# A change to a kernel

A Trainium2 kernel in raw Bass. Each change is traced through the code before it is run; then its result is given, and at the end why.

## The inputs

From the reference program:

~~~python
kernel_name = 'mk_macaron_d1_jaxref_r8_8792a2'
~~~

The reference program's inputs, by name, type and shape:

~~~text
L0_attn_hidden_states: float32 [8, 512, 128]
L0_attn_attention_mask: int32 [4, 512]
L0_attn_Wk: float32 [128, 128]
L0_attn_bk: float32 [128]
L0_attn_Wka: float32 [128, 128]
L0_attn_bka: float32 [128]
L0_attn_Wv: float32 [128, 128]
L0_attn_bv: float32 [128]
L0_attn_gamma: float32 [128]
L0_attn_beta: float32 [128]
L0_ffn_W_fc: float32 [512, 128]
L0_ffn_W_proj: float32 [128, 512]
~~~

## The kernel

This version passes the check below. Parts that the changes do not touch are left out, as marked.

~~~python
import math
from contextlib import ExitStack
import numpy as np
import concourse.bass as bass
from concourse import mybir
P = 128
F32 = mybir.dt.float32
F32R = mybir.dt.float32r
BF16 = mybir.dt.bfloat16
U8, U16, I32, FP8 = mybir.dt.uint8, mybir.dt.uint16, mybir.dt.int32, mybir.dt.float8e4
I32 = mybir.dt.int32
ALU = mybir.AluOpType
ACT = mybir.ActivationFunctionType
AXIS = mybir.AxisListType
LN_EPS = 1e-5
SPIKE_DECAY, SPIKE_THRESHOLD, SPIKE_STEPS = 0.9, 1.0, 5
FF_JOBS = [("first", b) for b in range(7)] + \
          [("second", 0)] + \
          [("first", 7)] + \
          [("second", b) for b in range(1, 8)]
ATT_STEP = [3, 4, 5, 7, 8, 9, 10, 11]
CONTRACT_ORDER = (0, 1, 2, 3)
DVE_SQUARES = [(0,), ()]
LAST_DVE_SQUARES = (1,)
POOL_SQUARES = [(0,), ()]
SIGN_ADDS = [4, 0]
POOL_SIGN_ADDS = [0, 2]
FP8_STEP = 2.0**-9
ATT_SETS = 3
class FeedForward:
    def __init__(self, i):
        self.layer, self.batch = FF_JOBS[i]
        self.index, self.lane, self.turn = i, i % 2, i // 2
        self.dve_squares = DVE_SQUARES[i in ATT_STEP] if i < len(FF_JOBS) - 2 else LAST_DVE_SQUARES
        self.pool_squares = [c for c in POOL_SQUARES[i in ATT_STEP] if c not in self.dve_squares]
        self.act_squares = [c for c in CONTRACT_ORDER if c not in self.dve_squares and c not in self.pool_squares]
        self.sign_adds = SIGN_ADDS[i in ATT_STEP]
        self.pool_sign_adds = POOL_SIGN_ADDS[i in ATT_STEP]
    def before(self, amount):
        return sum(amount(FeedForward(k)) for k in range(self.lane, self.index, 2))
def feed_forward(i):
    return [FeedForward(i)] if 0 <= i < len(FF_JOBS) else []
def attention(i):
    return [ATT_STEP.index(i)] if i in ATT_STEP else []
# ... lines 45 to 52 left out
def spike_levels():
    levels = []
    for k in range(1, SPIKE_STEPS + 1):
        low, high = (int(np.float32(v).view(np.uint32)) for v in (0.1, 2.0))
        while high - low > 1:
            mid = (low + high) // 2
            if spike_count(np.uint32(mid).view(np.float32)) >= k:
                high = mid
            else:
                low = mid
        levels.append(np.uint32(low).view(np.float32))
    return levels
def sign_form(level):
    ulp = 2.0 ** (int(np.floor(np.log2(level))) - 23)
    middle2 = 2 * int(float(level) / ulp) + 1
    for k in range(1, 4096):
        scale = 2**23 + k
        product = scale * middle2
        bias = float(np.float32(product * ulp * 2.0**-24))
        off = abs(int(bias / ulp * 2.0**24) - product)
        if off < 2**21:
            return scale * 2.0**-23, -bias
    raise ValueError("no scale separates the two")
# ... lines 76 to 80 left out
    half, middle = reach, 1.0
    for _ in range(50):
        middle = (1 + middle**2 * half**2 - half**4 / 8) ** 0.25
# ... lines 84 to 91 left out
    log_scale = -math.log(2) * 2.0**-23
    log_bias = math.log(2) * (127 - mu) + math.log(middle)
    return log_scale, log_bias, root, centre, c0 - centre**2
def macaron_kernel(nc, x, wk, bk, wka, bka, wv, bv, gamma, beta, w_fc, w_proj, out):
    NB, S, D = x.shape
    NT = S // P
    FF = w_fc.shape[0]
    NC = FF // P
    HALF = S // 2
    assert D == P and S == 512 and FF == 512
    assert sorted(FF_JOBS) == sorted((l, b) for l in ("first", "second") for b in range(NB))
    for b in range(NB):
        assert FF_JOBS.index(("first", b)) + 3 <= ATT_STEP[b] <= FF_JOBS.index(("second", b)) - 3
    KEY_SCALE = float(1.0 / np.sqrt(np.float32(D)))
    LEVELS = [sign_form(level) for level in spike_levels()]
    NL = len(LEVELS)
    LOG_SCALE, LOG_BIAS, ROOT, CENTRE, REST = inverse_form()
    RESIDUAL_STEP = 0.5 / SPIKE_STEPS
    WARM_UP, WARM_UP_TURN, WARM_UP_FIRST = 14, 8, 10
    STEPS = len(FF_JOBS) + 3
    FIRST_STEP = -3
    EPS_OF = {0: LN_EPS, 1: LN_EPS, "att": LN_EPS * LN_EPS / (1.0 + LN_EPS)}
    ATT_GAMMA_SCALE = 1.0 / math.sqrt(1.0 + LN_EPS)
    with ExitStack() as ctx:
        def sb(name, shape, dtype=F32):
            return ctx.enter_context(nc.sbuf_tensor(name, shape, dtype))
        def sem(name):
            return ctx.enter_context(nc.semaphore(name))
        def bank(name):
            return ctx.enter_context(nc.psum_tensor(name, [P, 512], F32))
        LANES = (0, 1)
        KINDS = (0, 1, "att")
        hidden = [bank(f"hidden{c}") for c in range(NC)]
        count_bank = hidden[NC - 1]
        work = [bank(f"work{l}") for l in LANES]
        att_work, att_value = bank("att_work"), bank("att_value")
        ident = sb("ident", [P, P])
        ident16 = sb("ident16", [P, P], BF16)
        ones = sb("ones", [P, S])
        minus_half = sb("minus_half", [P, NT])
# ... lines 132 to 137 left out
        proj_t = sb("proj_t", [P, NC, P])
# ... lines 139 to 144 left out
        x_of = {k: [sb(f"x_{k}_{b}", [P, NT, P]) for b in range(NB)] for k in ("first", "att", "second", "out")}
        NEXT = {"first": "att", "second": "out"}
# ... lines 147 to 155 left out
        square = [sb(f"square{l}", [P, NC, S]) for l in LANES]
        signs = [sb(f"signs{l}", [P, NL, S], U8) for l in LANES]
        sign_sum = [sb(f"sign_sum{l}", [P, S], U8) for l in LANES]
# ... lines 159 to 180 left out
        fc_hi_made, fc_ready, proj_ready = sem("fc_hi_made"), sem("fc_ready"), sem("proj_ready")
# ... lines 182 to 184 left out
        out_stored = sem("out_stored")
        def sems(name, kinds):
            return {k: sem(f"{name}_{k}") for k in kinds}
# ... lines 188 to 195 left out
        signs_made = sems("signs_made", LANES)
        sign_sum_made, pool_sum_made = sems("sign_sum_made", LANES), sems("pool_sum_made", LANES)
        x_made = sems("x_made", ("att", "second", "out"))
        key_mm, value_mm, att_mm = sem("key_mm"), sem("value_mm"), sem("att_mm")
        weight_made, sum_made, guess_made = sem("weight_made"), sem("sum_made"), sem("guess_made")
        weight_key_made, guess_sum_made = sem("weight_key_made"), sem("guess_sum_made")
        guess_share_made, off_square_made = sem("guess_share_made"), sem("off_square_made")
        near_share_made, share_key_made = sem("near_share_made"), sem("share_key_made")
        guess_consts_made = sem("guess_consts_made")
        pooled_made, attended_made, attended_turned = sem("pooled_made"), sem("attended_made"), sem("attended_turned")
        def flat(tile):
            return tile[:].rearrange("p t d -> p (t d)")
        def wait_relu(engine, j, c):
            engine.wait_ge(relu_made[j.lane], NC * j.turn + c + 1)
        def wait_dve_square(engine, j, c):
            engine.wait_ge(squares_dve[j.lane], j.before(lambda k: len(k.dve_squares)) + j.dve_squares.index(c) + 1)
        x_tiles = x.rearrange("b (t p) d -> b p t d", p=P)
        out_tiles = out.rearrange("b (t p) d -> b p t d", p=P)
        block = ctx.enter_context(nc.Block())
        @block.sync
        def _(sp):
            sp.dma_start(x_of["first"][0][:], x_tiles[0]).then_inc(x_loaded[0], 16)
            sp.dma_start(proj_raw[:], w_proj.rearrange("d (c f) -> d c f", f=P)).then_inc(proj_loaded, 16)
            sp.dma_start(x_of["first"][1][:], x_tiles[1]).then_inc(x_loaded[1], 16)
            for k, w in enumerate((wk, wv, wka)):
                sp.dma_start(att_raw[:, k, :], w).then_inc(att_loaded, 16)
            sp.dma_start(x_of["first"][2][:], x_tiles[2]).then_inc(x_loaded[2], 16)
            for k, v in enumerate((bk, bv, bka, gamma, beta)):
                sp.dma_start(vectors[:, k:k + 1], v.rearrange("(p a) -> p a", a=1)).then_inc(vectors_loaded, 16)
            for b in range(3, NB):
                sp.dma_start(x_of["first"][b][:], x_tiles[b]).then_inc(x_loaded[b], 16)
            for b in range(NB):
                sp.wait_ge(x_made["out"], b + 1)
                sp.dma_start(out_tiles[b], x_of["out"][b][:]).then_inc(out_stored, 16)
            sp.wait_ge(out_stored, 16 * NB)
        @block.gpsimd
        def _(pool):
            nc.gpsimd.memset(ident[:], 0.0).then_inc(zeros_made, 1)
# ... lines 234 to 249 left out
            def ff_normalise(j):
                normalise(j.lane, j.turn, x_of[j.layer][j.batch], by_dve=j.index == 0)
            def att_normalise(b):
                normalise("att", b, x_of["att"][b])
            def ff_squares(j):
                for c in j.pool_squares:
                    wait_relu(pool, j, c)
                    nc.gpsimd.tensor_tensor(square[j.lane][:, c, :], relu[j.lane][:, c, :], relu[j.lane][:, c, :],
                                            ALU.mult).then_inc(squares_pool[j.lane], 1)
            def ff_pool_sum(j, k):
                if k <= j.pool_sign_adds:
                    pool.wait_ge(signs_made[j.lane], NL * j.turn + k + 1)
                    so_far = signs[j.lane][:, 0, :]
                    if k > 1:
                        so_far = sign_sum[j.lane][:]
                        pool.wait_ge(pool_sum_made[j.lane], j.before(lambda other: other.pool_sign_adds) + k - 1)
                    elif j.turn:
                        pool.wait_ge(count_made[j.lane], j.turn)
                    nc.gpsimd.tensor_tensor(sign_sum[j.lane][:].bitcast(I32), so_far.bitcast(I32),
                                            signs[j.lane][:, k, :].bitcast(I32),
                                            ALU.add).then_inc(pool_sum_made[j.lane], 1)
            def att_guess_sum(b):
                pool.wait_ge(guess_made, b + 1)
                if b >= 2:
                    pool.wait_ge(share_key_made, b - 1)
                nc.gpsimd.tensor_tensor(guess_sum[b % 2][:], weight_sum[b % ATT_SETS][:], guess[b % 2][:],
                                        ALU.mult).then_inc(guess_sum_made, 1)
            def att_guess_share(b):
                pool.wait_ge(weight_key_made, b + 1)
                if b >= 2:
                    pool.wait_ge(near_share_made, b - 1)
                nc.gpsimd.tensor_tensor(guess_share[b % 2][:], weight_key[b % 2][:], guess[b % 2][:],
                                        ALU.mult).then_inc(guess_share_made, 1)
            for i in range(FIRST_STEP, STEPS):
                for j in feed_forward(i - 1):
                    ff_pool_sum(j, 1)
                for b in attention(i - 1):
                    att_guess_share(b)
                for j in feed_forward(i - 1):
                    ff_pool_sum(j, 2)
                for b in attention(i + 1):
                    att_normalise(b)
                for j in feed_forward(i + 2):
                    ff_normalise(j)
                for b in attention(i):
                    att_guess_sum(b)
                for j in feed_forward(i + 1):
                    ff_squares(j)
        @block.scalar
        def _(act):
            act.dma_start(fc_raw[:], w_fc.rearrange("(c p) d -> p c d", p=P)).then_inc(fc_loaded, 16)
# ... lines 301 to 303 left out
            def ff_relu(j, c):
                act.wait_ge(hidden_made[j.lane], NC * j.turn + c + 1)
                nc.scalar.activation(relu[j.lane][:, c, :], hidden[c][:], ACT.Relu).then_inc(relu_made[j.lane], 1)
            def ff_square(j, c):
                if c in j.act_squares:
                    wait_relu(act, j, c)
                    nc.scalar.activation(square[j.lane][:, c, :], relu[j.lane][:, c, :],
                                         ACT.Square).then_inc(squares_act[j.lane], 1)
            def ff_sign(j, k):
                if k == 0:
                    act.wait_ge(y_made[j.lane], j.turn + 1)
                if k == 0 and j.turn:
                    act.wait_ge(count_made[j.lane], j.turn)
                scale, bias = LEVELS[k]
                nc.scalar.activation(signs[j.lane][:, k, :], work[j.lane][:], ACT.Sign, bias=bias,
                                     scale=scale).then_inc(signs_made[j.lane], 1)
            def att_part_hi(b):
                act.wait_ge(turned["att"], b + 1)
                if b >= ATT_SETS:
                    act.wait_ge(value_mm, b - ATT_SETS + 1)
                nc.scalar.activation(att_hi[b % ATT_SETS][:], att_work[:], ACT.Copy).then_inc(hi_made["att"], 1)
# ... lines 325 to 333 left out
            def att_guess(b):
                act.wait_ge(sum_made, b + 1)
                if b == 0:
                    act.wait_ge(guess_consts_made, 2)
                if b >= 2:
                    act.wait_ge(guess_share_made, b - 1)
                nc.scalar.activation(guess[b % 2][:], weight_sum[b % ATT_SETS][:].bitcast(I32), ACT.Exp,
                                     bias=log_bias[:, 0:1], scale=LOG_SCALE).then_inc(guess_made, 1)
            def att_off_square(b):
                act.wait_ge(guess_sum_made, b + 1)
                if b >= 2:
                    act.wait_ge(near_share_made, b - 1)
                nc.scalar.activation(off_square[b % 2][:], guess_sum[b % 2][:], ACT.Square,
                                     bias=off_centre[:, 0:1]).then_inc(off_square_made, 1)
# ... lines 348 to 351 left out
            for i in range(FIRST_STEP, STEPS):
                for b in attention(i - 1):
                    att_guess(b)
                for j in feed_forward(i - 1):
                    ff_sign(j, 0)
                for b in attention(i):
                    att_part_hi(b)
                for j in feed_forward(i - 1):
                    ff_sign(j, 1)
                for j in feed_forward(i):
                    ff_relu(j, 0)
                for j in feed_forward(i - 1):
                    ff_sign(j, 2)
                for j in feed_forward(i):
                    ff_relu(j, 1)
                    ff_square(j, 0)
                for j in feed_forward(i - 1):
                    ff_sign(j, 3)
                for j in feed_forward(i):
                    ff_square(j, 1)
                for b in attention(i):
                    att_weight(b)
                for b in attention(i - 1):
                    att_off_square(b)
                for j in feed_forward(i):
                    ff_relu(j, 2)
                for j in feed_forward(i - 1):
                    ff_sign(j, 4)
                for j in feed_forward(i):
# ... lines 381 to 386 left out
        def _(dve):
# ... lines 388 to 408 left out
            def att_layer_norm(b):
                dve.wait_ge(x_made["att"], b + 1)
                layer_norm("att", b, x_of["att"][b])
            def first_normalise(j):
                dve.wait_ge(rstd_made[j.lane], 1)
                for t in range(NT):
                    nc.vector.tensor_scalar(normed[j.lane][:, t, :], x_of[j.layer][j.batch][:, t, :],
                                            neg_mean[j.lane][:, t:t + 1], rstd[j.lane][:, t:t + 1], ALU.add,
                                            ALU.mult).then_inc(normed_made[j.lane], 1)
            def ff_lo(j):
                dve.wait_ge(hi_made[j.lane], j.turn + 1)
                nc.vector.tensor_tensor(in_lo[j.lane][:], work[j.lane][:], in_hi[j.lane][:].bitcast(F32),
                                        ALU.subtract).then_inc(lo_made[j.lane], 1)
            def att_part_lo(b):
                dve.wait_ge(hi_made["att"], b + 1)
                nc.vector.tensor_tensor(att_lo[b % ATT_SETS][:], att_work[:], att_hi[b % ATT_SETS][:].bitcast(F32),
                                        ALU.subtract).then_inc(lo_made["att"], 1)
            def ff_dve_square(j, c):
                if c in j.dve_squares:
                    wait_relu(dve, j, c)
                    nc.vector.tensor_tensor(square[j.lane][:, c, :], relu[j.lane][:, c, :], relu[j.lane][:, c, :],
                                            ALU.mult).then_inc(squares_dve[j.lane], 1)
            def ff_sum_sign(j, k):
                if k <= j.sign_adds:
                    dve.wait_ge(signs_made[j.lane], NL * j.turn + k + 1)
                    so_far = signs[j.lane][:, 0, :]
                    if k > 1:
                        so_far = sign_sum[j.lane][:]
                        dve.wait_ge(sign_sum_made[j.lane], j.before(lambda other: other.sign_adds) + k - 1)
                    nc.vector.tensor_tensor(sign_sum[j.lane][:].bitcast(U16), so_far.bitcast(U16),
                                            signs[j.lane][:, k, :].bitcast(U16), ALU.add).then_inc(sign_sum_made[j.lane], 1)
            def ff_add(j):
                dve.wait_ge(count_made[j.lane], j.turn + 1)
                nc.vector.scalar_tensor_tensor(
                    flat(x_of[NEXT[j.layer]][j.batch]), count_bank[:], RESIDUAL_STEP / FP8_STEP,
                    flat(x_of[j.layer][j.batch]), ALU.mult, ALU.add).then_inc(x_made[NEXT[j.layer]], 1)
            def att_sum(b):
                dve.wait_ge(weight_made, b + 1)
                nc.vector.tensor_tensor_scan(weight_sum[b % ATT_SETS][:], ones[:], weight[b % ATT_SETS][:], 0.0,
                                             ALU.mult, ALU.add).then_inc(sum_made, 1)
            def att_weight_key(b):
                dve.wait_ge(key_mm, b + 1)
                if b >= 2:
                    dve.wait_ge(guess_share_made, b - 1)
                nc.vector.scalar_tensor_tensor(weight_key[b % 2][:], att_work[:], kv_bias[:, 0:1],
                                               weight[b % ATT_SETS][:], ALU.add,
                                               ALU.mult).then_inc(weight_key_made, 1)
            def att_near_share(b):
                dve.wait_ge(off_square_made, b + 1)
                dve.wait_ge(guess_share_made, b + 1)
                if b:
                    dve.wait_ge(share_key_made, b)
                nc.vector.scalar_tensor_tensor(near_share[:], off_square[b % 2][:], REST, guess_share[b % 2][:],
                                               ALU.add, ALU.mult).then_inc(near_share_made, 1)
            def att_share_key(b):
                dve.wait_ge(near_share_made, b + 1)
                if b:
                    dve.wait_ge(pooled_made, b)
                nc.vector.scalar_tensor_tensor(share_key[:], guess_sum[b % 2][:], ROOT, near_share[:],
                                               ALU.subtract, ALU.mult).then_inc(share_key_made, 1)
            def att_pool(b):
                dve.wait_ge(share_key_made, b + 1)
                nc.vector.tensor_tensor_scan(pooled[:], ones[:], share_key[:], 0.0, ALU.mult,
                                             ALU.subtract).then_inc(pooled_made, 1)
            def att_product(b):
                dve.wait_ge(pooled_made, b + 1)
                dve.wait_ge(value_mm, b + 1)
                if b:
                    dve.wait_ge(attended_turned, b)
                nc.vector.scalar_tensor_tensor(attended[:], att_value[:], kv_bias[:, 1:2], pooled[:],
                                               ALU.add, ALU.mult).then_inc(attended_made, 1)
            def att_add(b):
                dve.wait_ge(attended_turned, b + 1)
                nc.vector.tensor_tensor(flat(x_of["second"][b]), att_value[:], flat(x_of["att"][b]), ALU.add).then_inc(x_made["second"], 1)
            def fc_split_ident():
                dve.wait_ge(ident_made, 1)
                nc.vector.tensor_copy(ident16[:], ident[:]).then_inc(ident16_made, 1)
            def fc_low_part():
                dve.wait_ge(fc_hi_made, 1)
                nc.vector.tensor_tensor(flat(fc_lo), hidden[2][:], flat(fc_hi).bitcast(F32),
                                        ALU.subtract).then_inc(fc_ready, 1)
# ... lines 490 to 514 left out
            nc.vector.memset(off_centre[:], -CENTRE).then_inc(guess_consts_made, 1)
            nc.vector.memset(log_bias[:], LOG_BIAS).then_inc(guess_consts_made, 1)
            for i in range(FIRST_STEP, STEPS):
                for j in feed_forward(i - 2):
                    ff_sum_sign(j, 1)
                    ff_sum_sign(j, 2)
                for b in attention(i - 3):
                    att_add(b)
                for j in feed_forward(i):
                    if j.index == 0:
                        ff_lo(j)
                for j in feed_forward(i + 1):
                    ff_layer_norm(j)
                    if j.index == 0:
                        fc_split_ident()
                        first_normalise(j)
                for b in attention(i - 1):
                    att_sum(b)
                for b in attention(i - 2):
                    att_near_share(b)
                for b in attention(i - 1):
                    att_weight_key(b)
                for j in feed_forward(i - 2):
                    ff_sum_sign(j, 3)
                    ff_sum_sign(j, 4)
                for b in attention(i - 2):
                    att_share_key(b)
                for j in feed_forward(i):
                    if j.index > 0:
                        ff_lo(j)
                for b in attention(i - 2):
                    att_pool(b)
                for j in feed_forward(i - 2):
                    ff_add(j)
                for b in attention(i - 2):
                    att_product(b)
                for b in attention(i):
                    att_part_lo(b)
                for j in feed_forward(i):
                    ff_dve_square(j, 1)
                    ff_dve_square(j, 0)
                for b in attention(i + 1):
                    att_layer_norm(b)
                if i == -1:
                    fc_low_part()
                if i == 0:
                    attention_weights()
# ... lines 562 to 566 left out
        def _(pe):
            def product(dst, w_hi, w_lo, x_hi, x_lo, wait_lo=None):
                nc.tensor.matmul(dst, w_lo, x_hi, start=True, stop=False)
                nc.tensor.matmul(dst, w_hi, x_hi, start=False, stop=False)
                if wait_lo:
                    pe.wait_ge(*wait_lo)
                return nc.tensor.matmul(dst, w_hi, x_lo, start=False, stop=True)
            def ff_turn(j):
                if j.turn:
                    pe.wait_ge(signs_made[j.lane], NL * j.turn)
                for t in range(NT):
                    pe.wait_ge(normed_made[j.lane], NT * j.turn + t + 1)
                    last = nc.tensor.transpose(work[j.lane][:, t * P:(t + 1) * P], normed[j.lane][:, t, :], ident[:])
                last.then_inc(turned[j.lane], 1)
            def ff_expand(j, c):
                if c == 0:
                    pe.wait_ge(hi_made[j.lane], j.turn + 1)
                for last in feed_forward(j.index - 1):
                    wait_relu(pe, last, c)
                if hidden[c] is count_bank:
                    for last in feed_forward(j.index - 2):
                        pe.wait_ge(x_made[NEXT[last.layer]], last.batch + 1)
                product(hidden[c][:], fc_hi[:, c, :], fc_lo[:, c, :], in_hi[j.lane][:],
                        in_lo[j.lane][:], (lo_made[j.lane], j.turn + 1) if c == 0 else None
                        ).then_inc(hidden_made[j.lane], 1)
            def ff_contract(j, c):
                if j.index == 0:
                    pe.wait_ge(proj_ready, 1)
                if c in j.dve_squares:
                    wait_dve_square(pe, j, c)
                elif c in j.act_squares:
                    made = j.before(lambda k: len(k.act_squares)) + j.act_squares.index(c) + 1
                    pe.wait_ge(squares_act[j.lane], made)
                else:
                    made = j.before(lambda k: len(k.pool_squares)) + j.pool_squares.index(c) + 1
                    pe.wait_ge(squares_pool[j.lane], made)
                mm = nc.tensor.matmul(work[j.lane][:], proj_t[:, c, :], square[j.lane][:, c, :],
                                      start=(c == CONTRACT_ORDER[0]), stop=(c == CONTRACT_ORDER[-1]))
                if c == CONTRACT_ORDER[-1]:
                    mm.then_inc(y_made[j.lane], 1)
            def ff_count(j):
                adds = j.sign_adds + j.pool_sign_adds
                addends = [sign_sum[j.lane][:]] + [signs[j.lane][:, k, :] for k in range(adds + 1, NL)]
                if j.sign_adds:
                    pe.wait_ge(sign_sum_made[j.lane], j.before(lambda other: other.sign_adds) + j.sign_adds)
                else:
                    made = j.before(lambda other: other.pool_sign_adds) + j.pool_sign_adds
                    pe.wait_ge(pool_sum_made[j.lane], made)
                if adds < NL - 1:
                    pe.wait_ge(signs_made[j.lane], NL * (j.turn + 1))
                for last in feed_forward(j.index + 1) or [j]:
                    wait_relu(pe, last, NC - 1)
                for t in range(NT):
                    tokens = slice(t * P, (t + 1) * P)
                    for k, addend in enumerate(addends):
                        last = nc.tensor.matmul(count_bank[:, tokens], addend[:, tokens].bitcast(FP8), ident16[:],
                                                start=(k == 0), stop=(k == len(addends) - 1))
                last.then_inc(count_made[j.lane], 1)
# ... lines 625 to 634 left out
            def att_key_attention(b):
                pe.wait_ge(lo_made["att"], b + 1)
                att_mm_of(b, 2, att_work[:]).then_inc(att_mm, 1)
            def att_keys(b):
                pe.wait_ge(weight_made, b + 1)
                att_mm_of(b, 0, att_work[:]).then_inc(key_mm, 1)
            def att_values(b):
                if b:
                    pe.wait_ge(x_made["second"], b)
                att_mm_of(b, 1, att_value[:]).then_inc(value_mm, 1)
            def att_turn_back(b):
                pe.wait_ge(attended_made, b + 1)
                for t in range(NT):
                    last = nc.tensor.transpose(att_value[:, t * P:(t + 1) * P], attended[:, t * P:(t + 1) * P], ident[:])
                last.then_inc(attended_turned, 1)
# ... lines 650 to 662 left out
            for i in range(FIRST_STEP, STEPS):
                for j in feed_forward(i):
                    ff_turn(j)
                for j in feed_forward(i - 1):
                    ff_contract(j, 2)
                    ff_contract(j, 3)
                for b in attention(i):
                    att_turn(b)
                for j in feed_forward(i - 2):
                    ff_count(j)
                if i == 0:
                    for _ in range(WARM_UP_FIRST):
                        nc.tensor.transpose(hidden[0][:, 0:P], ident[:], ident[:])
                    pe.wait_ge(fc_ready, 1)
                for j in feed_forward(i):
                    ff_expand(j, 0)
                    ff_expand(j, 1)
                if i == 0:
                    pe.wait_ge(ident16_made, 1)
                    pe.wait_ge(att_loaded, 16 * 3)
                    for a in range(3):
# ... lines 684 to 698 left out
                for j in feed_forward(i):
                    ff_expand(j, 2)
                    ff_expand(j, 3)
                for b in attention(i - 2):
                    att_turn_back(b)
                for b in attention(i):
                    att_key_attention(b)
                for j in feed_forward(i):
                    ff_contract(j, 0)
                    ff_contract(j, 1)
                for b in attention(i):
                    att_keys(b)
                for b in attention(i - 1):
                    att_values(b)
_INS = ["L0_attn_hidden_states", "L0_attn_Wk", "L0_attn_bk", "L0_attn_Wka", "L0_attn_bka", "L0_attn_Wv",
        "L0_attn_bv", "L0_attn_gamma", "L0_attn_beta", "L0_ffn_W_fc", "L0_ffn_W_proj"]
def kernel(**inputs):
# ... lines 716 to 721 left out
    for name in _INS:
        a = _np.ascontiguousarray(inputs[name])
        arrays[f"in_{name}_dram"] = a
        args.append(nc.dram_tensor(f"in_{name}_dram", a.shape, _mybir.dt.from_np(a.dtype), kind="ExternalInput").ap())
    shape = inputs["L0_attn_hidden_states"].shape
    out = nc.dram_tensor("out_0_dram", shape, _mybir.dt.float32, kind="ExternalOutput").ap()
# ... lines 728 to 731 left out
~~~

## The check

Each version is built for the chip and then run in the instruction-level simulator with its race detector on. The run must end, and the outputs must be finite and agree with the reference within bounds. A version can fail by a data race, a semaphore race, a deadlock, NaN or inf, wrong values, a read of memory that it has not written, or a refusal by the build. The simulator fills memory that was never written with NaN and refuses most reads of bytes that still belong to an earlier tile.

## Change 1, to the kernel above

~~~diff
--- before.py
+++ after.py
@@ -21,9 +21,10 @@
 ATT_STEP = [3, 4, 5, 7, 8, 9, 10, 11]
 CONTRACT_ORDER = (0, 1, 2, 3)
 DVE_SQUARES = [(0,), ()]
-LAST_DVE_SQUARES = (1,)
+NEXT_TO_LAST_DVE_SQUARES = (1,)
+LAST_SQUARES = {"pool": (0,), "dve": (1, 2), "act": (3,)}
 POOL_SQUARES = [(0,), ()]
-SIGN_ADDS = [4, 0]
+SIGN_ADDS = [4, 2]
 POOL_SIGN_ADDS = [0, 2]
 FP8_STEP = 2.0**-9
 ATT_SETS = 3
@@ -31,11 +32,18 @@
     def __init__(self, i):
         self.layer, self.batch = FF_JOBS[i]
         self.index, self.lane, self.turn = i, i % 2, i // 2
-        self.dve_squares = DVE_SQUARES[i in ATT_STEP] if i < len(FF_JOBS) - 2 else LAST_DVE_SQUARES
+        self.dve_squares = DVE_SQUARES[i in ATT_STEP] if i < len(FF_JOBS) - 2 else NEXT_TO_LAST_DVE_SQUARES
         self.pool_squares = [c for c in POOL_SQUARES[i in ATT_STEP] if c not in self.dve_squares]
         self.act_squares = [c for c in CONTRACT_ORDER if c not in self.dve_squares and c not in self.pool_squares]
         self.sign_adds = SIGN_ADDS[i in ATT_STEP]
         self.pool_sign_adds = POOL_SIGN_ADDS[i in ATT_STEP]
+        self.is_last = i == len(FF_JOBS) - 1
+        if self.is_last:
+            self.pool_squares, self.dve_squares, self.act_squares = (LAST_SQUARES[e] for e in ("pool", "dve", "act"))
+        self.by_pairs = i >= len(FF_JOBS) - 2
+        self.sign_parts = 5
+        if self.by_pairs:
+            self.sign_parts, self.sign_adds, self.pool_sign_adds = 3, 2, 0
     def before(self, amount):
         return sum(amount(FeedForward(k)) for k in range(self.lane, self.index, 2))
 def feed_forward(i):
@@ -92,6 +100,21 @@
     log_scale = -math.log(2) * 2.0**-23
     log_bias = math.log(2) * (127 - mu) + math.log(middle)
     return log_scale, log_bias, root, centre, c0 - centre**2
+def pair_form(low, high):
+    def after(value):
+        return np.uint32(int(value.view(np.uint32)) + 1).view(np.float32)
+    def stepped(scale, value, bias):
+        return np.float32(float(scale) * float(value) + float(bias))
+    near = int(np.float32(1 / (float(high) - float(low))).view(np.uint32))
+    for off in sorted(range(-64, 65), key=abs):
+        scale = np.uint32(near + off).view(np.float32)
+        middle = np.float32(0.5 - float(scale) * (float(low) + float(after(low))) / 2)
+        for ulps in range(-3, 4):
+            bias = np.uint32(int(middle.view(np.uint32)) + ulps).view(np.float32)
+            if (stepped(scale, low, bias) <= 0.5 < stepped(scale, after(low), bias)
+                    and stepped(scale, high, bias) < 1.5 <= stepped(scale, after(high), bias)):
+                return float(scale), float(bias)
+    raise ValueError("no scale meets both levels")
 def macaron_kernel(nc, x, wk, bk, wka, bka, wv, bv, gamma, beta, w_fc, w_proj, out):
     NB, S, D = x.shape
     NT = S // P
@@ -103,8 +126,11 @@
     for b in range(NB):
         assert FF_JOBS.index(("first", b)) + 3 <= ATT_STEP[b] <= FF_JOBS.index(("second", b)) - 3
     KEY_SCALE = float(1.0 / np.sqrt(np.float32(D)))
-    LEVELS = [sign_form(level) for level in spike_levels()]
+    SPIKE_LEVELS = spike_levels()
+    LEVELS = [sign_form(level) for level in SPIKE_LEVELS]
     NL = len(LEVELS)
+    STAIRS = [(ACT.Relu, pair_form(*SPIKE_LEVELS[0:2])), (ACT.Sign, LEVELS[4]),
+              (ACT.Relu, pair_form(*SPIKE_LEVELS[2:4]))]
     LOG_SCALE, LOG_BIAS, ROOT, CENTRE, REST = inverse_form()
     RESIDUAL_STEP = 0.5 / SPIKE_STEPS
     WARM_UP, WARM_UP_TURN, WARM_UP_FIRST = 14, 8, 10
@@ -125,6 +151,8 @@
         count_bank = hidden[NC - 1]
         work = [bank(f"work{l}") for l in LANES]
         att_work, att_value = bank("att_work"), bank("att_value")
+        last_lane = (len(FF_JOBS) - 1) % 2
+        y_tiles = [work[last_lane], att_work, att_value, hidden[0]]
         ident = sb("ident", [P, P])
         ident16 = sb("ident16", [P, P], BF16)
         ones = sb("ones", [P, S])
@@ -196,6 +224,8 @@
         signs_made = sems("signs_made", LANES)
         sign_sum_made, pool_sum_made = sems("sign_sum_made", LANES), sems("pool_sum_made", LANES)
         x_made = sems("x_made", ("att", "second", "out"))
+        y_tile_made, sign_tile_made = sem("y_tile_made"), sem("sign_tile_made")
+        first_pair_added, sum_tile_made, x_tile_made = sem("first_pair_added"), sem("sum_tile_made"), sem("x_tile_made")
         key_mm, value_mm, att_mm = sem("key_mm"), sem("value_mm"), sem("att_mm")
         weight_made, sum_made, guess_made = sem("weight_made"), sem("sum_made"), sem("guess_made")
         weight_key_made, guess_sum_made = sem("weight_key_made"), sem("guess_sum_made")
@@ -224,10 +254,13 @@
                 sp.dma_start(vectors[:, k:k + 1], v.rearrange("(p a) -> p a", a=1)).then_inc(vectors_loaded, 16)
             for b in range(3, NB):
                 sp.dma_start(x_of["first"][b][:], x_tiles[b]).then_inc(x_loaded[b], 16)
-            for b in range(NB):
+            for b in range(NB - 1):
                 sp.wait_ge(x_made["out"], b + 1)
                 sp.dma_start(out_tiles[b], x_of["out"][b][:]).then_inc(out_stored, 16)
-            sp.wait_ge(out_stored, 16 * NB)
+            for t in range(NT):
+                sp.wait_ge(x_tile_made, t + 1)
+                sp.dma_start(out_tiles[NB - 1][:, t, :], x_of["out"][NB - 1][:, t, :]).then_inc(out_stored, 16)
+            sp.wait_ge(out_stored, 16 * (NB - 1 + NT))
         @block.gpsimd
         def _(pool):
             nc.gpsimd.memset(ident[:], 0.0).then_inc(zeros_made, 1)
@@ -258,7 +291,7 @@
                                             ALU.mult).then_inc(squares_pool[j.lane], 1)
             def ff_pool_sum(j, k):
                 if k <= j.pool_sign_adds:
-                    pool.wait_ge(signs_made[j.lane], NL * j.turn + k + 1)
+                    pool.wait_ge(signs_made[j.lane], j.before(lambda other: other.sign_parts) + k + 1)
                     so_far = signs[j.lane][:, 0, :]
                     if k > 1:
                         so_far = sign_sum[j.lane][:]
@@ -275,6 +308,7 @@
                 nc.gpsimd.tensor_tensor(guess_sum[b % 2][:], weight_sum[b % ATT_SETS][:], guess[b % 2][:],
                                         ALU.mult).then_inc(guess_sum_made, 1)
             def att_guess_share(b):
+                pool.wait_ge(guess_made, b + 1)
                 pool.wait_ge(weight_key_made, b + 1)
                 if b >= 2:
                     pool.wait_ge(near_share_made, b - 1)
@@ -283,8 +317,8 @@
             for i in range(FIRST_STEP, STEPS):
                 for j in feed_forward(i - 1):
                     ff_pool_sum(j, 1)
-                for b in attention(i - 1):
-                    att_guess_share(b)
+                for j in feed_forward(i):
+                    ff_squares(j)
                 for j in feed_forward(i - 1):
                     ff_pool_sum(j, 2)
                 for b in attention(i + 1):
@@ -292,9 +326,8 @@
                 for j in feed_forward(i + 2):
                     ff_normalise(j)
                 for b in attention(i):
+                    att_guess_share(b)
                     att_guess_sum(b)
-                for j in feed_forward(i + 1):
-                    ff_squares(j)
         @block.scalar
         def _(act):
             act.dma_start(fc_raw[:], w_fc.rearrange("(c p) d -> p c d", p=P)).then_inc(fc_loaded, 16)
@@ -309,13 +342,26 @@
                     wait_relu(act, j, c)
                     nc.scalar.activation(square[j.lane][:, c, :], relu[j.lane][:, c, :],
                                          ACT.Square).then_inc(squares_act[j.lane], 1)
+            def last_signs():
+                for t in range(NT):
+                    tokens = slice(t * P, (t + 1) * P)
+                    act.wait_ge(y_tile_made, t + 1)
+                    for k, (func, (scale, bias)) in enumerate(STAIRS):
+                        nc.scalar.activation(signs[last_lane][:, k, tokens], y_tiles[t][:, 0:P], func, bias=bias,
+                                             scale=scale).then_inc(sign_tile_made, 1)
             def ff_sign(j, k):
+                if j.is_last:
+                    if k == 0:
+                        last_signs()
+                    return
                 if k == 0:
                     act.wait_ge(y_made[j.lane], j.turn + 1)
                 if k == 0 and j.turn:
                     act.wait_ge(count_made[j.lane], j.turn)
-                scale, bias = LEVELS[k]
-                nc.scalar.activation(signs[j.lane][:, k, :], work[j.lane][:], ACT.Sign, bias=bias,
+                if k >= j.sign_parts:
+                    return
+                func, (scale, bias) = STAIRS[k] if j.by_pairs else (ACT.Sign, LEVELS[k])
+                nc.scalar.activation(signs[j.lane][:, k, :], work[j.lane][:], func, bias=bias,
                                      scale=scale).then_inc(signs_made[j.lane], 1)
             def att_part_hi(b):
                 act.wait_ge(turned["att"], b + 1)
@@ -337,6 +383,7 @@
                     act.wait_ge(guess_consts_made, 2)
                 if b >= 2:
                     act.wait_ge(guess_share_made, b - 1)
+                    act.wait_ge(guess_sum_made, b - 1)
                 nc.scalar.activation(guess[b % 2][:], weight_sum[b % ATT_SETS][:].bitcast(I32), ACT.Exp,
                                      bias=log_bias[:, 0:1], scale=LOG_SCALE).then_inc(guess_made, 1)
             def att_off_square(b):
@@ -352,28 +399,26 @@
             for i in range(FIRST_STEP, STEPS):
                 for b in attention(i - 1):
                     att_guess(b)
-                for j in feed_forward(i - 1):
-                    ff_sign(j, 0)
                 for b in attention(i):
                     att_part_hi(b)
                 for j in feed_forward(i - 1):
+                    ff_sign(j, 0)
                     ff_sign(j, 1)
                 for j in feed_forward(i):
                     ff_relu(j, 0)
                 for j in feed_forward(i - 1):
                     ff_sign(j, 2)
                 for j in feed_forward(i):
+                    ff_square(j, 0)
                     ff_relu(j, 1)
-                    ff_square(j, 0)
-                for j in feed_forward(i - 1):
-                    ff_sign(j, 3)
-                for j in feed_forward(i):
-                    ff_square(j, 1)
                 for b in attention(i):
                     att_weight(b)
+                for j in feed_forward(i - 1):
+                    ff_sign(j, 3)
                 for b in attention(i - 1):
                     att_off_square(b)
                 for j in feed_forward(i):
+                    ff_square(j, 1)
                     ff_relu(j, 2)
                 for j in feed_forward(i - 1):
                     ff_sign(j, 4)
@@ -428,16 +473,66 @@
                     wait_relu(dve, j, c)
                     nc.vector.tensor_tensor(square[j.lane][:, c, :], relu[j.lane][:, c, :], relu[j.lane][:, c, :],
                                             ALU.mult).then_inc(squares_dve[j.lane], 1)
+            def ff_sum_pairs(j, k):
+                if k > j.sign_adds:
+                    return
+                made = j.before(lambda other: other.sign_adds) + k - 1
+                dve.wait_ge(signs_made[j.lane], j.before(lambda other: other.sign_parts) + k + 1)
+                so_far = signs[j.lane][:, 1, :]
+                if k > 1:
+                    so_far = sign_sum[j.lane][:]
+                    dve.wait_ge(sign_sum_made[j.lane], made)
+                nc.vector.scalar_tensor_tensor(sign_sum[j.lane][:], signs[j.lane][:, 2 * (k - 1), :], 2.0, so_far,
+                                               ALU.min, ALU.add).then_inc(sign_sum_made[j.lane], 1)
+            def last_first_pair(j, t):
+                tokens = slice(t * P, (t + 1) * P)
+                dve.wait_ge(sign_tile_made, 3 * t + 2)
+                nc.vector.scalar_tensor_tensor(sign_sum[j.lane][:, tokens], signs[j.lane][:, 0, tokens], 2.0,
+                                               signs[j.lane][:, 1, tokens], ALU.min,
+                                               ALU.add).then_inc(first_pair_added, 1)
+            def last_second_pair(j, t):
+                tokens = slice(t * P, (t + 1) * P)
+                dve.wait_ge(sign_tile_made, 3 * t + 3)
+                dve.wait_ge(first_pair_added, t + 1)
+                nc.vector.scalar_tensor_tensor(sign_sum[j.lane][:, tokens], signs[j.lane][:, 2, tokens], 2.0,
+                                               sign_sum[j.lane][:, tokens], ALU.min,
+                                               ALU.add).then_inc(sum_tile_made, 1)
+            def last_add(j, t):
+                tokens = slice(t * P, (t + 1) * P)
+                dve.wait_ge(sum_tile_made, t + 1)
+                nc.vector.scalar_tensor_tensor(x_of["out"][j.batch][:, t, :], sign_sum[j.lane][:, tokens],
+                                               RESIDUAL_STEP, x_of["second"][j.batch][:, t, :], ALU.mult,
+                                               ALU.add).then_inc(x_tile_made, 1)
+            def last_tiles(j):
+                for t in range(NT):
+                    last_first_pair(j, t)
+                    if t:
+                        last_add(j, t - 1)
+                    last_second_pair(j, t)
+                last_add(j, NT - 1)
             def ff_sum_sign(j, k):
-                if k <= j.sign_adds:
-                    dve.wait_ge(signs_made[j.lane], NL * j.turn + k + 1)
+                if j.is_last:
+                    if k == 1:
+                        last_tiles(j)
+                    return
+                if j.by_pairs:
+                    ff_sum_pairs(j, k)
+                    return
+                n = k - j.pool_sign_adds
+                if 1 <= n <= j.sign_adds:
+                    dve.wait_ge(signs_made[j.lane], j.before(lambda other: other.sign_parts) + k + 1)
                     so_far = signs[j.lane][:, 0, :]
                     if k > 1:
                         so_far = sign_sum[j.lane][:]
-                        dve.wait_ge(sign_sum_made[j.lane], j.before(lambda other: other.sign_adds) + k - 1)
+                    if n > 1:
+                        dve.wait_ge(sign_sum_made[j.lane], j.before(lambda other: other.sign_adds) + n - 1)
+                    elif j.pool_sign_adds:
+                        dve.wait_ge(pool_sum_made[j.lane], j.before(lambda other: other.pool_sign_adds) + k - 1)
                     nc.vector.tensor_tensor(sign_sum[j.lane][:].bitcast(U16), so_far.bitcast(U16),
                                             signs[j.lane][:, k, :].bitcast(U16), ALU.add).then_inc(sign_sum_made[j.lane], 1)
             def ff_add(j):
+                if j.is_last:
+                    return
                 dve.wait_ge(count_made[j.lane], j.turn + 1)
                 nc.vector.scalar_tensor_tensor(
                     flat(x_of[NEXT[j.layer]][j.batch]), count_bank[:], RESIDUAL_STEP / FP8_STEP,
@@ -515,11 +610,6 @@
             nc.vector.memset(off_centre[:], -CENTRE).then_inc(guess_consts_made, 1)
             nc.vector.memset(log_bias[:], LOG_BIAS).then_inc(guess_consts_made, 1)
             for i in range(FIRST_STEP, STEPS):
-                for j in feed_forward(i - 2):
-                    ff_sum_sign(j, 1)
-                    ff_sum_sign(j, 2)
-                for b in attention(i - 3):
-                    att_add(b)
                 for j in feed_forward(i):
                     if j.index == 0:
                         ff_lo(j)
@@ -528,33 +618,46 @@
                     if j.index == 0:
                         fc_split_ident()
                         first_normalise(j)
+                for j in feed_forward(i - 2):
+                    ff_sum_sign(j, 1)
                 for b in attention(i - 1):
                     att_sum(b)
+                for j in feed_forward(i - 2):
+                    ff_sum_sign(j, 2)
+                for j in feed_forward(i - 1):
+                    if j.is_last:
+                        ff_dve_square(j, 1)
+                        ff_dve_square(j, 2)
                 for b in attention(i - 2):
                     att_near_share(b)
+                for j in feed_forward(i - 2):
+                    ff_sum_sign(j, 3)
+                for b in attention(i - 2):
+                    att_share_key(b)
                 for b in attention(i - 1):
                     att_weight_key(b)
                 for j in feed_forward(i - 2):
-                    ff_sum_sign(j, 3)
                     ff_sum_sign(j, 4)
                 for b in attention(i - 2):
-                    att_share_key(b)
+                    att_pool(b)
                 for j in feed_forward(i):
                     if j.index > 0:
                         ff_lo(j)
-                for b in attention(i - 2):
-                    att_pool(b)
-                for j in feed_forward(i - 2):
-                    ff_add(j)
                 for b in attention(i - 2):
                     att_product(b)
                 for b in attention(i):
                     att_part_lo(b)
-                for j in feed_forward(i):
-                    ff_dve_square(j, 1)
-                    ff_dve_square(j, 0)
+                for j in feed_forward(i - 2):
+                    ff_add(j)
                 for b in attention(i + 1):
                     att_layer_norm(b)
+                for b in attention(i - 2):
+                    att_add(b)
+                for j in feed_forward(i):
+                    ff_dve_square(j, 0)
+                for j in feed_forward(i):
+                    if not j.is_last:
+                        ff_dve_square(j, 1)
                 if i == -1:
                     fc_low_part()
                 if i == 0:
@@ -573,7 +676,7 @@
                 return nc.tensor.matmul(dst, w_hi, x_lo, start=False, stop=True)
             def ff_turn(j):
                 if j.turn:
-                    pe.wait_ge(signs_made[j.lane], NL * j.turn)
+                    pe.wait_ge(signs_made[j.lane], j.before(lambda other: other.sign_parts))
                 for t in range(NT):
                     pe.wait_ge(normed_made[j.lane], NT * j.turn + t + 1)
                     last = nc.tensor.transpose(work[j.lane][:, t * P:(t + 1) * P], normed[j.lane][:, t, :], ident[:])
@@ -589,9 +692,7 @@
                 product(hidden[c][:], fc_hi[:, c, :], fc_lo[:, c, :], in_hi[j.lane][:],
                         in_lo[j.lane][:], (lo_made[j.lane], j.turn + 1) if c == 0 else None
                         ).then_inc(hidden_made[j.lane], 1)
-            def ff_contract(j, c):
-                if j.index == 0:
-                    pe.wait_ge(proj_ready, 1)
+            def wait_square(j, c):
                 if c in j.dve_squares:
                     wait_dve_square(pe, j, c)
                 elif c in j.act_squares:
@@ -600,21 +701,50 @@
                 else:
                     made = j.before(lambda k: len(k.pool_squares)) + j.pool_squares.index(c) + 1
                     pe.wait_ge(squares_pool[j.lane], made)
+            def ff_contract(j, c):
+                if j.index == 0:
+                    pe.wait_ge(proj_ready, 1)
+                if j.is_last:
+                    if c == 0:
+                        wait_square(j, 0)
+                        for t in range(NT):
+                            last_contract(j, t, 0)
+                    return
+                wait_square(j, c)
                 mm = nc.tensor.matmul(work[j.lane][:], proj_t[:, c, :], square[j.lane][:, c, :],
                                       start=(c == CONTRACT_ORDER[0]), stop=(c == CONTRACT_ORDER[-1]))
                 if c == CONTRACT_ORDER[-1]:
                     mm.then_inc(y_made[j.lane], 1)
+            def last_contract(j, t, c):
+                if c == 0 and y_tiles[t] is att_work:
+                    pe.wait_ge(weight_key_made, NB)
+                if c == 0 and y_tiles[t] is att_value:
+                    pe.wait_ge(x_made["second"], NB)
+                mm = nc.tensor.matmul(y_tiles[t][:, 0:P], square[j.lane][:, c, t * P:(t + 1) * P], proj_t[:, c, :],
+                                      start=(c == 0), stop=(c == NC - 1))
+                if c == NC - 1:
+                    mm.then_inc(y_tile_made, 1)
+            def last_contract_tiles(j):
+                order = [(0, 1), (1, 1), (0, 2), (0, 3), (1, 2), (1, 3), (2, 1), (2, 2), (2, 3), (3, 1), (3, 2), (3, 3)]
+                waited = set()
+                for t, c in order:
+                    if c not in waited:
+                        wait_square(j, c)
+                        waited.add(c)
+                    last_contract(j, t, c)
             def ff_count(j):
-                adds = j.sign_adds + j.pool_sign_adds
-                addends = [sign_sum[j.lane][:]] + [signs[j.lane][:, k, :] for k in range(adds + 1, NL)]
+                if j.is_last:
+                    return
+                adds = j.pool_sign_adds + j.sign_adds
+                addends = [sign_sum[j.lane][:]] + [signs[j.lane][:, k, :] for k in range(adds + 1, j.sign_parts)]
                 if j.sign_adds:
                     pe.wait_ge(sign_sum_made[j.lane], j.before(lambda other: other.sign_adds) + j.sign_adds)
                 else:
                     made = j.before(lambda other: other.pool_sign_adds) + j.pool_sign_adds
                     pe.wait_ge(pool_sum_made[j.lane], made)
-                if adds < NL - 1:
-                    pe.wait_ge(signs_made[j.lane], NL * (j.turn + 1))
-                for last in feed_forward(j.index + 1) or [j]:
+                if adds < j.sign_parts - 1:
+                    pe.wait_ge(signs_made[j.lane], j.before(lambda other: other.sign_parts) + j.sign_parts)
+                for last in feed_forward(j.index + 1):
                     wait_relu(pe, last, NC - 1)
                 for t in range(NT):
                     tokens = slice(t * P, (t + 1) * P)
@@ -665,18 +795,27 @@
                     ff_turn(j)
                 for j in feed_forward(i - 1):
                     ff_contract(j, 2)
-                    ff_contract(j, 3)
                 for b in attention(i):
                     att_turn(b)
+                for j in feed_forward(i - 1):
+                    ff_contract(j, 3)
                 for j in feed_forward(i - 2):
                     ff_count(j)
+                for j in feed_forward(i - 1):
+                    if j.is_last:
+                        last_contract_tiles(j)
                 if i == 0:
                     for _ in range(WARM_UP_FIRST):
                         nc.tensor.transpose(hidden[0][:, 0:P], ident[:], ident[:])
                     pe.wait_ge(fc_ready, 1)
                 for j in feed_forward(i):
                     ff_expand(j, 0)
+                for b in attention(i - 2):
+                    att_turn_back(b)
+                for j in feed_forward(i):
                     ff_expand(j, 1)
+                for b in attention(i):
+                    att_key_attention(b)
                 if i == 0:
                     pe.wait_ge(ident16_made, 1)
                     pe.wait_ge(att_loaded, 16 * 3)
@@ -699,17 +838,14 @@
                 for j in feed_forward(i):
                     ff_expand(j, 2)
                     ff_expand(j, 3)
-                for b in attention(i - 2):
-                    att_turn_back(b)
-                for b in attention(i):
-                    att_key_attention(b)
+                for b in attention(i - 1):
+                    att_values(b)
                 for j in feed_forward(i):
                     ff_contract(j, 0)
-                    ff_contract(j, 1)
                 for b in attention(i):
                     att_keys(b)
-                for b in attention(i - 1):
-                    att_values(b)
+                for j in feed_forward(i):
+                    ff_contract(j, 1)
 _INS = ["L0_attn_hidden_states", "L0_attn_Wk", "L0_attn_bk", "L0_attn_Wka", "L0_attn_bka", "L0_attn_Wv",
         "L0_attn_bv", "L0_attn_gamma", "L0_attn_beta", "L0_ffn_W_fc", "L0_ffn_W_proj"]
 def kernel(**inputs):
~~~

### Trace

1. Hunks in order.
 - Constants: `NEXT_TO_LAST_DVE_SQUARES`, `LAST_SQUARES`, `SIGN_ADDS = [4, 2]`. Job class: `is_last`, `by_pairs`, `sign_parts`.
 - `pair_form`, `STAIRS`; `y_tiles` = work1, att_work, att_value, hidden0; five new semaphores.
 - Sync: batch 7 is stored in four tiles.
 - Pool: sign wait counts, extra `guess_made` wait, squares moved to `feed_forward(i)`, share moved next to sum.
 - ACT: `last_signs`, stairs, extra `guess_sum_made` wait, reordering.
 - DVE: pair sums, last tiles, split Pool/DVE sums, reordering; `att_add` one step earlier.
 - PE: `wait_square`, `last_contract`, count changes, reordering.

2. Job numbers. There are 16 jobs. Job 15 has lane 1, turn 7; job 14 has lane 0, turn 7. Both have 3 sign parts and 2 DVE adds. Squares of 14 are DVE (1,), Pool (0,), ACT (2,3); of 15, Pool (0,), DVE (1,2), ACT (3,). Each chunk has one owner, and `wait_square` picks the same owner.

3. Do the sign counts agree? `ff_turn` waits for `before(sign_parts)`: 5 at turn 1, 35 at turn 7. Job 14 adds 36 to 38. `ff_sum_pairs` k=1 waits 37, k=2 waits 38. ACT emits k=0..2 and returns for 3 and 4. The counts agree.

4. Split sums in an attention-step job, say job 3 (lane 1, turn 1). Pool does k=1,2. DVE k=3 gives n=1 and waits `pool_sum_made` at before + 2; k=4 gives n=2 and waits `sign_sum_made` at before + 1. Job 1 made 4, so k=4 waits 5 and PE waits 6. `adds` is 4 everywhere before job 14, so the sole addend is `sign_sum`. Could Pool's next k=1 overwrite it early? `pool.wait_ge(count_made[j.lane], j.turn)` closes that. A DVE k=1 is reached through `signs_made`, whose ACT producer waited for `count_made`.

5. Arithmetic. The I32 Pool add is an exact integer add by the Trainium skill's GPSIMD page. DVE U16 lanes stay below 2^24, exact in fp32. Stairs: Relu of levels 0,1 rounds to 0, 1 or at least 2 and `min 2.0` caps it; Sign of level 4 gives 0/1 after the same narrowing as the other signs; Relu of levels 2,3 gives 0..2. `so_far` for k=1 is signs 1 with in0 signs 0; for k=2 in0 is signs 2. The total is 0..5, still an fp8 subnormal for job 14. `pair_form` raises if two levels coincide; `spike_count` is left out, so that rests unseen.

6. Layout of the last job. `matmul(y_tiles[t][:, 0:P], square[..tokens], proj_t[:, c, :])` has K = 128 hidden units, M = 128 tokens, N = 128 features. Tokens are on partitions, matching `x_of["second"][7][:, t, :]`, so no transpose is lacking. `RESIDUAL_STEP` without the FP8 division fits a direct integer sum.

7. Are the four banks free at step 15?
 - work1: `ff_hi` and `ff_lo` of job 15 read it; `ff_expand(15,0)` waited for both.
 - att_work: the wait for `weight_key_made` 8 covers the last reader.
 - att_value: `x_made["second"]` 8 comes from `att_add(7)`, DVE step 13.
 - hidden0: `wait_square(15,0)` follows Pool's square, which waited for `relu_made`, so ACT's read is complete.
 Each tile's accumulation group is alone in its bank: start at c=0, then 1,2,3 in `order`. Every tile gets all four chunks. Count 14 goes to hidden3, after `wait_relu(15, 3)`. No bank is shared.

8. `last_signs` has no `count_made` wait: may it overwrite signs of job 13 still being read? It waits `y_tile_made`; PE raised that after count 13, which waited for the DVE sums of 13. Matmuls complete in order, so PE's reads of `sign_sum[1]` have also finished. Ordered.

9. DVE last tiles: at t=0 the sign waits are 2 then 3; at t=3, 11 then 12. The second pair waits `first_pair_added` t+1, the add waits `sum_tile_made` t+1. These carry the same-engine read-after-write waits. Sync waits `x_tile_made` 1..4; `x_made["out"]` reaches 7 from seconds 0..6, and `16 * 11` stores are counted.

10. Did moving Pool's share cycle? Pool step i: share(i) needs `guess_made` (ACT step i+1 start) and `weight_key_made` (DVE step i+1). ACT reaches i+1 after `ff_sign(i-1,4)` and `off_square(i-1)`, which needs sum(i-1), Pool step i-1. DVE reaches weight_key after signs 1..3 of job i-1 and near/share_key(i-1), all fed by ACT step i. Pool issued pool sums and `ff_normalise(i+2)` before blocking. No cycle.

11. `guess[b % 2]`: readers share(b-2) and sum(b-2). Both waits are now present, necessary since sum follows share. `weight_key[b % 2]` waits share b-2; `guess_sum` waits share_key b-2. `att_sum(b)` reuses a slot of b-3, whose share_key precedes it on DVE and depends on its guess_sum.

12. `att_add` at ATT+2: seconds sit at ATT+4 or later (3→7, 7→11, 11→15), and their layer norm runs at step m-1, at least one step later. `att_turn_back` follows `ff_expand(j,0)`, and DVE's `att_product` needs `value_mm` from PE step i-1. `ff_expand(j,3)` needs `ff_add(i-2)`, whose count precedes it on PE. `att_values(b)` needs `att_add(b-1)`, which needs the turn-back already issued. These close.

13. Tail. DVE step 16: pair sums of 14 need three signs, from ACT step 15, whose `ff_relu(15,0)` needs expand(15,0) and hence `ff_lo(15)` at DVE step 15. Then squares 1,2 of 15. PE step 16: count 14, then tiles. ACT square 3 of job 15 should issue in the left-out tail of the ACT step; that call is not printed. Step 17 runs `last_tiles`; the loop reaches 18.

14. Legality. New operands: ACT reads PSUM and writes U8 in SBUF; DVE takes U8 and fp32 from SBUF. `Relu` takes a float bias as `Sign` did; how a builder materialises it is not printed. PSUM writes are matmuls only. Five extra semaphores are small; SBUF does not grow.

15. Weighing: no fault on the printed lines. The riskiest access is tile 3's write to hidden0 while ACT may still read it, closed by `wait_square(j, 0)` before `last_contract(j, t, 0)`. The residue is float biases and unseen `spike_count`. Forecast: a pass.

Verdict before the run: it passes the check (chance of passing: 85 in 100).

### Result

The version passed the check. It also gave the right result on a Trainium2 chip.

## Why change 1 passed

A near version failed with a data race:

~~~text
RaceCondition: Single-core race (core 0)
READ(guess0) without proper synchronization with prior op WRITE(guess0) which is Activation instruction #55, but this READ is only synchronized with Activation instructions through #47.
Prior Instruction I-481 : ACT Activation wait:S[guess_consts_made]>=2 out=[dt.float32@guess0_set:[[512, 128], [1, 512]]] in=[dt.int32@weight_sum0_set:[[512, 128], [1, 512]], dt.float32@log_bias_set:[[1, 128], [1, 1]], -0.00000008262958294867817, 0] func=ActivationFunctionType.Exp  update:S[guess_made]++1
[cut]
~~~

From that version to this one:

~~~diff
--- before.py
+++ after.py
@@ -309,4 +309,5 @@
                                         ALU.mult).then_inc(guess_sum_made, 1)
             def att_guess_share(b):
+                pool.wait_ge(guess_made, b + 1)
                 pool.wait_ge(weight_key_made, b + 1)
                 if b >= 2:
@@ -383,4 +384,5 @@
                 if b >= 2:
                     act.wait_ge(guess_share_made, b - 1)
+                    act.wait_ge(guess_sum_made, b - 1)
                 nc.scalar.activation(guess[b % 2][:], weight_sum[b % ATT_SETS][:].bitcast(I32), ACT.Exp,
                                      bias=log_bias[:, 0:1], scale=LOG_SCALE).then_inc(guess_made, 1)
~~~

The easiest break is the moved read of `guess`. In the old Pool order `att_guess_sum(b)` waited for `guess_made` in one step and `att_guess_share(b)` followed on the same queue in the next, so that wait covered both reads. The change puts `att_guess_share(b)` first. Its other wait at batch 0, `weight_key_made`, follows `key_mm` and `weight_made`, neither of which says that `att_guess(b)` has finished. The line `pool.wait_ge(guess_made, b + 1)` keeps it right.

The near version lacks that line. Its message names WRITE(guess0) by Activation instruction #55, an Exp that waits for `guess_consts_made`, so it is batch 0. The reader was synchronized only through #47. The reader is not named; it is likely the multiply in `att_guess_share(0)`.

The swap also turns the last reader round. `guess_share_made` at `b - 1` used to come after the sum's read of the same slot; now the sum is later, and `act.wait_ge(guess_sum_made, b - 1)` states the order for the overwrite of `guess[b % 2]` beside it. By the printed code the line is redundant: `att_off_square(b - 2)`, earlier on the same ACT queue, already waits for `guess_sum_made` at `b - 1`. The message shows nothing about this second line, and its omission alone was not run. The deciding rule, from the code and the message: each cross-engine read or overwrite needs a wait that implies the exact prior access.

The trace in hindsight. The forecast was right. Step 11 treated the overwrite side: "Both waits are now present, necessary since sum follows share." Step 10 counted `guess_made` among the needs of the moved share, but used it only to look for a cycle; that the old order supplied this wait through the sum was never said. Step 15 ranked tile 3's write to hidden0 as riskiest, and that write is guarded as stated.

The word "necessary" in step 11 is false: the wait in `att_off_square(b - 2)` on the same queue already covers the sum's read, so the added `guess_sum_made` wait is harmless but not needed. Steps 5, 13 and 14 rested partly on unseen lines or on how the builder treats float biases: `spike_count`, the last ACT square. The pass settles that these build, run and agree for these inputs.

To carry over. When two readers of a double-buffered tile swap places on one queue, check that the new first reader is behind a wait that implies the producer's write, and that the producer's reuse wait, or an earlier wait on its queue, covers the new last reader.
